# A change to a kernel

A Trainium2 kernel in Tile. Each change is traced through the code before it is run; then its result is given, and at the end why.

## The inputs

The reference program's inputs, by name, type and shape:

~~~text
x: float32 [16, 128, 1024]
ctx_4096: float32 [16, 128, 1024]
g_xattn: float32 [1]
g_ffn: float32 [1]
L0_xattn_Wq: float32 [1024, 1024]
L0_xattn_Wk: float32 [1024, 256]
L0_xattn_Wv: float32 [1024, 256]
L0_xattn_Wo: float32 [1024, 1024]
L0_ffn_W_gate: float32 [2752, 1024]
L0_ffn_W_up: float32 [2752, 1024]
L0_ffn_W_down: float32 [1024, 2752]
~~~

## The kernel

This version passes the check below.

~~~python
import math
from contextlib import ExitStack
import concourse.bass as bass
import concourse.tile as tile
from concourse import bass_isa, mybir
from concourse._compat import with_exitstack
from concourse.bass import ts
from concourse.masks import make_identity
F32 = mybir.dt.float32
F32R = mybir.dt.float32r
AF = mybir.ActivationFunctionType
ALU = mybir.AluOpType
PSUM = bass.MemoryType.PSUM
DRAM = bass.MemoryType.DRAM
P = 128
NTOK = 2048
D = 1024
KT = D // P
FF = 2752
NFT = 22
KV = 8
G = 4
HD = 32
TB = 512
ONES = 16
VW = 2 * HD + ONES
NBLK = NTOK // TB
BPB = TB // P
EPS = 1e-5
SCALE = 1.0 / math.sqrt(HD)
KQ = KT // 2
NGRP = NTOK // (2 * TB)
CHUNKS = (range(0, 8), range(8, 16), range(16, 22))
BANK = {1: "x", 2: "y", 3: "z", 4: "x", 5: "z", 6: "x", 7: "x"}
ORDER = (1, 5, 6, 2, 7, 3, 4)
QUARTERS = ("m6", "m7", "m3", "m4")
MOST, REST, ALL = slice(0, TB // 2), slice(TB // 2, TB), slice(0, TB)
FIRST = ((1, ALL), (2, ALL), (6, MOST), (5, MOST), (7, MOST), (5, REST), (6, REST), (7, REST), (3, ALL), (4, ALL))
LEAD = 20
RATE = 0.99
@with_exitstack
def flamingo_kernel(ctx: ExitStack, tc: tile.TileContext, x, ctxt, gx, gf, wqkv, wo, wgu, wd, out):
    nc = tc.nc
    def pool(name, side=None, space=None):
        kw = {"name": name, "bufs": 1}
        if side:
            kw["side"] = side
        if space:
            kw["space"] = space
        return tc.tile_pool(**kw)
    cst = ctx.enter_context(pool("cst", "left"))
    dr = ctx.enter_context(pool("dr", None, DRAM))
    mA = ctx.enter_context(pool("mA", "right"))
    fx = ctx.enter_context(pool("fx", "right"))
    ident = cst.tile([P, P], F32, name="ident")
    make_identity(nc, ident)
    mhalf = cst.tile([P, 1], F32, name="mhalf")
    nc.gpsimd.memset(mhalf, -0.5)
    gate = cst.tile([P, 2], F32, name="gate")
    nc.sync.dma_start(gate[:, 0:1], gx.partition_broadcast(P))
    nc.sync.dma_start(gate[:, 1:2], gf.partition_broadcast(P))
    tg = cst.tile([P, 3], F32, name="tg")
    nc.scalar.activation(tg[:, 0:2], gate, AF.Tanh)
    nc.vector.tensor_scalar(tg[:, 2:3], tg[:, 1:2], -1.0, None, ALU.mult)
    qd, kd, vd = ([None] * NBLK for _ in range(3))
    for t in range(NBLK):
        qd[t] = dr.tile([KV // 2, 2, HD, 2 * G, TB], F32, name=f"qd{t}")
        kd[t] = dr.tile([2, HD, KV, TB], F32, name=f"kd{t}")
        vd[t] = dr.tile([TB, KV * VW], F32, name=f"vd{t}")
    od, rd, x1d = ([None] * (NTOK // P) for _ in range(3))
    for b in range(NTOK // P):
        od[b] = dr.tile([KV, VW, G, P], F32, name=f"od{b}")
        rd[b] = dr.tile([KV, G, P], F32, name=f"rd{b}")
        x1d[b] = dr.tile([P, D], F32, name=f"x1d{b}")
    hd = [[dr.tile([BPB, P, len(c), 2 * P], F32, name=f"hd{i}{g}") for g in range(NGRP)] for i, c in enumerate(CHUNKS)]
    def f32(a):
        return a.bitcast(F32)
    def split(h, l, src):
        nc.scalar.copy(h, src)
        nc.vector.tensor_tensor(l, src, f32(h), ALU.subtract)
    def mm3(ps, lh, ll, rh, rl, first, last):
        nc.tensor.matmul(ps, lh, rh, start=first, stop=False)
        nc.tensor.matmul(ps, lh, rl, start=False, stop=False)
        nc.tensor.matmul(ps, ll, rh, start=False, stop=last)
    def moments(st, i, half):
        if st is None:
            st = cst.tile([P, 2, 6], F32, name="bst", tag="bst", bufs=2)
        nc.vector.bn_stats(st[:, i, :], half)
        return st
    rs_ = cst.tile([P, NTOK // P], F32, name="rs_")
    nb_ = cst.tile([P, NTOK // P], F32, name="nb_")
    def layernorm(st, b):
        mv = cst.tile([P, 2], F32, name="mv", tag="mv", bufs=2)
        nc.vector.bn_aggr(mv, st)
        ve = cst.tile([P, 1], F32, name="ve", tag="ve", bufs=2)
        nc.vector.tensor_scalar(ve, mv[:, 1:2], EPS, None, ALU.add)
        nm = cst.tile([P, 1], F32, name="nm", tag="nm", bufs=2)
        nc.vector.tensor_scalar(nm, mv[:, 0:1], -1.0, None, ALU.mult)
        rs, nb = rs_[:, b : b + 1], nb_[:, b : b + 1]
        nc.gpsimd.tensor_tensor(rs, ve, mhalf, ALU.pow)
        nc.gpsimd.tensor_tensor(nb, nm, rs, ALU.mult)
        return rs, nb
    def projections(pp, ps_, quarters, hooks):
        seq = [(g, u) for g in range(NGRP) for u in (8, 9, 10, 11, *range(8))]
        ready, at, raws = [], [0], {}
        def room():
            return pp.tile([P, D], F32, name="raw4", tag="raw4", bufs=4)
        def bank():
            return ps_.tile([P, TB], F32, name="mm", tag="mm", bufs=4)
        def wload(i):
            if i < len(seq):
                raws[i] = room()
                nc.sync.dma_start(raws[i], wqkv[seq[i][1]])
        def wsplit():
            i = at[0]
            if i < len(seq):
                wh = pp.tile([P, D], F32R, name="wh", tag="wh", bufs=2)
                wl = pp.tile([P, D], F32R, name="wl", tag="wl", bufs=2)
                split(wh, wl, raws.pop(i))
                ready.append((wh, wl))
                at[0] += 1
                wload(i + 1)
        ctx_, craws = {}, {}
        def ctx_load(g, i):
            if g < NGRP and i < 2 * KQ:
                a, k = divmod(i, KQ)
                craws[i] = room()
                nc.sync.dma_start(
                    craws[i].rearrange("p (k t) -> p k t", k=2),
                    ctxt[ts(k, 2 * P), ts(2 * g + a, TB)].rearrange("(k p) t -> p k t", p=P),
                )
        def ctx_split(g, i):
            if g < NGRP:
                a, k = divmod(i, KQ)
                if k % 2 == 0:
                    n = QUARTERS[2 * a + k // 2]
                    ctx_[g, a, k // 2] = mA.tile([P, 2, KQ, TB], F32R, name=n, tag=n)
                c = ctx_[g, a, k // 2]
                s = slice(2 * (k % 2), 2 * (k % 2) + 2)
                split(c[:, 0, s], c[:, 1, s], craws.pop(i).rearrange("p (k t) -> p k t", k=2))
        xs, xn = {}, {}
        def xn_room():
            e = [
                fx.tile([P, KQ, TB], F32R, name="raw", tag="raw", bufs=2),
                fx.tile([P, KQ, TB], F32R, name="raw", tag="raw", bufs=2),
                fx.tile([P, KQ, TB], F32R, name="sum", tag="sum"),
                fx.tile([P, KQ, TB], F32R, name="sta", tag="sta"),
            ]
            o = [pp.tile([P, KQ, TB], F32R, name=f"xn{i}", tag=f"xn{i}") for i in range(4)]
            return [[z[0:2], z[2:4]] for z in (e, o)]
        def x_load(b):
            xs[b] = room()
            nc.sync.dma_start(xs[b], x[ts(b, P), :])
        def stats(b):
            st = moments(None, 0, xs[b][:, :512])
            layernorm(moments(st, 1, xs[b][:, 512:]), b)
        def normed(b):
            nc.vector.tensor_scalar(xs[b], xs[b], rs_[:, b : b + 1], nb_[:, b : b + 1], ALU.mult, ALU.add)
        def transposed(b):
            x_ = xs.pop(b)
            hl = xn[b // (2 * BPB)][b // BPB % 2]
            for h in range(2):
                pt = bank().rearrange("p (i t) -> p i t", t=P)
                for i in range(4):
                    nc.tensor.transpose(pt[:, i, :], x_[:, ts(4 * h + i, P)], ident)
                split(hl[0][h][:, :, ts(b % BPB, P)], hl[1][h][:, :, ts(b % BPB, P)], pt)
        def evacuate(ps, dst):
            e = pp.tile([P, 2, TB], F32R, name="e", tag="e", bufs=2)
            split(e[:, 0, :], e[:, 1, :], ps)
            nc.sync.dma_start(dst.rearrange("s d h t -> (d h) s t"), f32(e))
        vts = []
        for i in range(2):
            vts.append(pp.tile([P, KV, VW], F32R, name=f"vt{i}"))
            one = cst.tile([P, 1], F32, name=f"one{i}")
            nc.gpsimd.memset(one, 1.0)
            nc.gpsimd.tensor_copy(vts[i][:, :, HD : HD + ONES], one.unsqueeze(2).to_broadcast([P, KV, ONES]))
        def wo_load(i):
            z, k = i // 2, 2 * (i % 2)
            r = KQ * (z % 2) + k
            craws[i] = room()
            nc.sync.dma_start(
                craws[i].rearrange("p (k t) -> p k t", k=2), wo[r : r + 2, :, ts(z // 2, TB)].rearrange("k p d -> p k d")
            )
        def wo_split(i):
            z, k = i // 2, 2 * (i % 2)
            n = QUARTERS[z]
            if k == 0:
                quarters[n] = mA.tile([P, 2, KQ, TB], F32R, name=n, tag=n)
            m = quarters[n]
            split(m[:, 0, k : k + 2], m[:, 1, k : k + 2], craws.pop(i).rearrange("p (k t) -> p k t", k=2))
        todo = {}
        def at_step(g, q, *fns):
            todo.setdefault((g, q), []).extend(fns)
        def step(g, q):
            for fn in todo.pop((g, q), []):
                fn()
        n = 2 * BPB
        QS = 16
        for g in range(NGRP):
            first = g == 0
            for q in (0, 6, 8, 14, 16, 22, 24, 30, 32, 38, 40, 46):
                at_step(g, q, wsplit)
            for b in range(n):
                i = g * n + b
                if first:
                    q = (8, 9, 11, 12, 14, 15, 17, 18)[b]
                    at_step(g, q, lambda i=i: (stats(i), normed(i)))
                    at_step(g, q + 1, lambda i=i: transposed(i))
                    if b + 2 < n:
                        at_step(g, q + 1, lambda i=i: x_load(i + 2))
                else:
                    q = 2 * b
                    at_step(g, q, lambda i=i: normed(i))
                    at_step(g, q + 1, lambda i=i: transposed(i))
                    if b + 2 < n:
                        at_step(g, q + 1, lambda i=i: x_load(i + 2))
            if first:
                for b in range(n):
                    at_step(g, QS + b // 2 * 2 + 2 + b % 2, lambda b=n + b: x_load(b))
                    at_step(g, QS + b // 2 * 2 + 4 + b % 2, lambda b=n + b: (stats(b), xs.pop(b)))
                for i in range(n):
                    at_step(g, QS + 12 + 2 * i, lambda i=i: ctx_load(1, i))
                    at_step(g, QS + 14 + 2 * i if i < n - 1 else QS + 27, lambda i=i: ctx_split(1, i))
                for b in range(2):
                    at_step(g, QS + 30 + b, lambda b=n + b: x_load(b))
            else:
                for i in range(n):
                    at_step(g, QS - 1 + 2 * i, lambda i=i: wo_load(i))
                    at_step(g, QS + 1 + 2 * i, lambda i=i: wo_split(i))
                for q, fns in hooks.items():
                    at_step(g, QS + q, *fns)
        wload(0)
        for i in range(2):
            ctx_load(0, i)
        wsplit()
        for i in range(n):
            ctx_split(0, i)
            ctx_load(0, i + 2)
            if i == n - 3:
                x_load(0)
                x_load(1)
        for g in range(NGRP):
            xn[g] = xn_room()
            q = 0
            wk = []
            for a in range(2):
                for f in range(2):
                    if a == 0:
                        wk.append(ready.pop(0))
                    wh, wl = wk[f]
                    ps = bank()
                    for k in range(KT):
                        if k % 4 == 0:
                            step(g, q)
                            q += 1
                        c = ctx_[g, a, k // 4]
                        mm3(
                            ps, wh[:, ts(k, P)], wl[:, ts(k, P)], c[:, 0, k % 4], c[:, 1, k % 4], k == 0, k == KT - 1
                        )
                        if k == 3:
                            yield
                    evacuate(ps, kd[2 * g + a][:, ts(f, HD // 2)])
                    yield
            wv = []
            for a in range(2):
                acc = [bank() for _ in range(2)]
                acc = [acc[b // 2][:, ts(b % 2, 256)] for b in range(BPB)]
                for h in range(2):
                    if a == 0:
                        wv.append(ready.pop(0))
                    wh, wl = wv[h]
                    c = ctx_[g, a, h]
                    for b in range(BPB):
                        if b % 2 == 0:
                            step(g, q)
                            q += 1
                        for k in range(KQ):
                            s = ts(k, 256)
                            mm3(
                                acc[b], c[:, 0, k, ts(b, P)], c[:, 1, k, ts(b, P)], wh[:, s], wl[:, s],
                                h == k == b % 2 == 0, h == 1 and k == KQ - 1 and b % 2 == 1,
                            )
                        if b % 2:
                            if h == 1:
                                for i in (b - 1, b):
                                    vt = vts[i % 2]
                                    pv = acc[i].rearrange("p (h d) -> p h d", d=HD)
                                    split(vt[:, :, HD + ONES :], vt[:, :, :HD], pv)
                                    nc.sync.dma_start(
                                        vd[2 * g + a][ts(i, P), :], f32(vt).rearrange("p h d -> p (h d)")
                                    )
                            yield
            use = {}
            order = [(f + d, a) for f in (0, 2, 4, 6) for a in range(2) for d in range(2)]
            for f, a in order:
                if f not in use:
                    use[f] = ready.pop(0)
                wh, wl = use[f]
                xh, xl = xn[g][a]
                ps = bank()
                for k in range(KT):
                    h, kk = divmod(k, 4)
                    if kk == 0:
                        step(g, q)
                        q += 1
                    mm3(ps, wh[:, ts(k, P)], wl[:, ts(k, P)], xh[h][:, kk], xl[h][:, kk], k == 0, k == KT - 1)
                    if k == 3:
                        yield
                evacuate(ps, qd[2 * g + a][f // 2, :, ts(f % 2, HD // 2)])
                yield
    def attention(ap, ps_, cells, gap, lags, npr, nq, nb):
        units = [(m, j) for m in range(len(cells)) for j in range(2)]
        ks, vs, qs, ss, pr, mx, ph, pl, po = ({} for _ in range(9))
        done = {}
        later = {}
        def load_k(m):
            if m < len(cells):
                t, c, b = cells[m]
                bt = ts(b, P)
                ks[m] = ap.tile([96, 2, P], F32R, name="ks", tag="ks", bufs=2)
                h = slice(2 * c, 2 * c + 2)
                nc.sync.dma_start(f32(ks[m][:HD]), kd[t][0, :, h, bt])
                nc.sync.dma_start(f32(ks[m][HD:]), kd[t].rearrange("s d h t -> (s d) h t")[:, h, bt])
        def load_v(m):
            if m < len(cells):
                t, c, b = cells[m]
                vs[m] = ap.tile([P, 2, VW], F32R, name="vta", tag="vta", bufs=2)
                nc.sync.dma_start(
                    f32(vs[m]).rearrange("p h d -> p (h d)"), vd[t][ts(b, P), 2 * c * VW : (2 * c + 2) * VW]
                )
        def load_q(n):
            if n < len(units):
                m, j = units[n]
                t, c, b = cells[m]
                qs[n] = ap.tile([96, G, P], F32R, name="qs", tag="qs", bufs=nq)
                src = qd[t][c, :, :, ts(j, G), ts(b, P)]
                nc.sync.dma_start(f32(qs[n][: 2 * HD]), src.rearrange("s d h t -> (s d) h t"))
                nc.sync.dma_start(f32(qs[n][2 * HD :]), src[0])
        def scores(n):
            m, j = units[n]
            ss[n] = ps_.tile([P, TB], F32, name="sc", tag="sc", bufs=nb)
            nc.tensor.matmul(ss[n], ks[m][:, j, :], qs.pop(n), start=True, stop=True)
            load_q(n + nq)
            if j == 1:
                ks.pop(m)
                load_k(m + 2)
        def take(n):
            pr[n] = ap.tile([P, TB], F32, name="pr", tag="pr", bufs=npr)
            nc.scalar.copy(pr[n], ss.pop(n))
            mx[n] = ap.tile([P, TB], F32, name="mx", tag="mx")
            nc.gpsimd.partition_all_reduce(mx[n], pr[n], P, bass_isa.ReduceOp.max)
        def shift(n):
            nc.vector.tensor_tensor(pr[n], pr[n], mx.pop(n), ALU.subtract)
        def expo(n):
            nc.scalar.activation(pr[n], pr[n], AF.Exp, scale=SCALE)
            ph[n] = ap.tile([P, TB], F32R, name="ph", tag="ph", bufs=2)
            nc.scalar.copy(ph[n], pr[n])
        def rest(n):
            pl[n] = ap.tile([P, TB], F32R, name="pl", tag="pl", bufs=2)
            nc.vector.tensor_tensor(pl[n], pr.pop(n), f32(ph[n]), ALU.subtract)
        def gather(n):
            m, j = units[n]
            po[n] = ps_.tile([P, TB], F32, name="av", tag="av", bufs=nb)
            nc.tensor.matmul(po[n][:VW], vs[m][:, j, :], ph.pop(n), start=True, stop=False)
            nc.tensor.matmul(po[n][:VW], vs[m][:, j, :], pl.pop(n), start=False, stop=True)
            if j == 1:
                vs.pop(m)
                load_v(m + 2)
        def leave(n, i):
            m, j = units[n]
            t, c, b = cells[m]
            os_ = ap.tile([VW, G, P], F32, name="os", tag="os", bufs=2)
            copy = nc.vector.tensor_copy if gap == 1 and n % 2 else nc.scalar.copy
            copy(os_.rearrange("p g t -> p (g t)"), po.pop(n)[:VW])
            bb, k = t * BPB + b, 2 * c + j
            nc.sync.dma_start(od[bb][2 * (k % 4) + k // 4], os_)
            done[bb] = done.get(bb, 0) + 1
            if done[bb] == KV:
                rc = ap.tile([P, 32], F32, name="rc", tag="rc", bufs=2)
                def fetch():
                    nc.sync.dma_start(rc, od[bb][:, HD].rearrange("k g (r x) -> k (g r) x", x=32))
                def invert():
                    nc.vector.reciprocal(rc, rc)
                    nc.sync.dma_start(rd[bb].rearrange("k g (r x) -> (k g r) x", x=32), rc)
                later.setdefault(i + gap, []).append(fetch)
                later.setdefault(i + 4 * gap, []).append(invert)
        for n in range(nq):
            if n < 2:
                load_k(n)
            load_q(n)
        for m in range(2):
            load_v(m)
        for _ in range(4):
            yield
        n_units = len(units)
        steps = dict(zip((scores, take, shift, expo, rest, gather, leave), lags))
        order = (gather, scores, take, shift, expo, rest, leave) if gap == 1 else (rest, shift, scores, take, gather, leave, expo)
        last = (n_units - 1) * gap + max(lags)
        i = 0
        while i <= last or later:
            for fn in later.pop(i, []):
                fn()
            for fn in order:
                n = i - steps[fn]
                if n >= 0 and n % gap == 0 and n // gap < n_units:
                    n //= gap
                    if fn is leave:
                        leave(n, i)
                    else:
                        fn(n)
            yield
            i += 1
    fp = mB = psB = None
    def stile(i):
        n = "abc"[i]
        return (fx if i == 0 else fp).tile([P, 2, 2, KQ, P], F32R, name=f"st{n}", tag=f"st{n}")
    class Outer:
        def __init__(self, g):
            self.g = g
            self.raw, self.rr, self.o, self.xr, self.st = ({} for _ in range(5))
        def load(self, i):
            if i >= 2 * BPB:
                return
            b = self.g * 2 * BPB + i
            raw = fx.tile([P, 2, KV, P], F32, name="raw", tag="raw", bufs=2)
            src = od[b].rearrange("(k z) d g t -> z k d (g t)", z=2)
            for i_, d in enumerate((slice(HD + ONES, VW), slice(0, HD))):
                for z in range(2):
                    nc.sync.dma_start(raw[:, i_, ts(z, G)].rearrange("p g t -> p (g t)"), src[z, :, d])
            rr = fx.tile([P, 2, KV, P], F32, name="sum", tag="sum")[:, 0]
            for k in range(KV // 2):
                row = rd[b][2 * k : 2 * k + 2].rearrange("z g t -> (z g t)")
                nc.sync.dma_start(rr[ts(k, HD)].rearrange("p h t -> p (h t)"), row.partition_broadcast(HD))
            self.raw[i], self.rr[i] = raw, rr
        def rows(self, i):
            if i >= 2 * BPB:
                return
            b = self.g * 2 * BPB + i
            self.xr[i] = []
            for j in range(2):
                c = fp.tile([P, TB], F32, name="c", tag="c", bufs=5)
                nc.sync.dma_start(c, x[ts(b, P), ts(j, TB)])
                self.xr[i].append(c)
        def norm(self, i):
            raw = self.raw[i]
            nc.vector.tensor_tensor(raw[:, 0], raw[:, 0], raw[:, 1], ALU.add)
            nc.vector.tensor_tensor(raw[:, 0], raw[:, 0], self.rr.pop(i), ALU.mult)
        def part(self, i):
            raw = self.raw.pop(i)
            o = stile((i + 1) % 3 if i else 0)
            split(o[:, 0].rearrange("p h k t -> p (h k) t"), o[:, 1].rearrange("p h k t -> p (h k) t"), raw[:, 0])
            self.o[i] = o
        def product(self, i, cb, j, before=(None, None)):
            o = self.o[i]
            ps = psB.tile([P, TB], F32, name=f"b{'xz'[j]}", tag=f"b{'xz'[j]}", bufs=2)
            for h in range(2):
                if before[h]:
                    before[h]()
                w = cb[QUARTERS[2 * j + h]]
                for k in range(KQ):
                    mm3(ps, o[:, 0, h, k], o[:, 1, h, k], w[:, 0, k], w[:, 1, k], h == k == 0, h == 1 and k == KQ - 1)
            s = self.xr[i][j]
            nc.vector.scalar_tensor_tensor(s, ps, tg[:, 0:1], s, ALU.mult, ALU.add)
            b = self.g * 2 * BPB + i
            nc.sync.dma_start(x1d[b][:, ts(j, TB)], s)
            self.st[i] = moments(self.st.get(i), j, s)
        def second(self, i, meanwhile=None):
            rs, nb = layernorm(self.st.pop(i), self.g * 2 * BPB + i)
            z = fp.tile([P, 2, TB], F32, name="std", tag="std")
            if meanwhile:
                meanwhile()
            for j in range(2):
                nc.scalar.activation(z[:, j], self.xr[i][j], AF.Identity, bias=nb, scale=rs)
            self.xr[i] = z
        def transposed(self, i, mq):
            z = self.xr.pop(i)
            for q in range(2):
                pt = psB.tile([P, 4, P], F32, name=f"b{'yz'[q]}", tag=f"b{'yz'[q]}", bufs=2)
                for k in range(4):
                    nc.tensor.transpose(pt[:, k, :], z[:, q, ts(k, P)], ident)
                nc.scalar.copy(mq[q, i // BPB][:, :, ts(i % BPB, P)], pt)
    def still(raw, n, eng):
        sb = {}
        a = [[raw[:, i, j] for j in range(2)] for i in range(2)]
        s_ = fx.tile([P, 4, KQ, P], F32, name="sum", tag="sum")
        s1, s2, s3, s4 = (s_[:, i, :n] for i in (1, 0, 2, 3))
        sub, tt = ALU.subtract, eng.tensor_tensor
        def pair(i, names, src):
            k = len(names)
            c = stile(i) if i < 3 else fp.tile([P, 2, 1, KQ, P], F32R, name="std", tag="std")
            split(c[:, 0, :k, :n], c[:, 1, :k, :n], src)
            for i, name in enumerate(names):
                sb[name] = c[:, :, i]
        def first():
            tt(s1, a[1][0], a[1][1], sub)
            tt(s2, s1, a[0][0], sub)
            pair(0, (1, 2), raw[:, 0])
        def second():
            tt(s3, a[0][0], a[1][0], sub)
            tt(s4, a[0][1], s2, ALU.add)
            pair(1, (6, 5), s_[:, 0:2, :n])
        def third():
            pair(2, (7, 3), s_[:, 2:4, :n])
        def fourth():
            pair(3, (4,), raw[:, 1, 1:2])
        return sb, [first, second, third, fourth]
    def product(ps, st, mv, n, start, cols):
        for k in range(n):
            lh, ll, rh, rl = st[:, 0, k], st[:, 1, k], mv[:, 0, k, cols], mv[:, 1, k, cols]
            for i, (l_, r_) in enumerate(((lh, rh), (lh, rl), (ll, rh))):
                nc.tensor.matmul(
                    ps, l_, r_, start=start and k == i == 0, stop=k == n - 1 and i == 2, skip_group_check=not start
                )
    def mtile(name):
        return (mA if name in QUARTERS else mB).tile([P, 2, KQ, TB], F32R, name=name, tag=name)
    class Gated:
        def __init__(self, g, f):
            self.g, self.f, self.n = g, f, KQ
            self.after, self.before = {}, []
        def load(self):
            self.raw = fx.tile([P, 2, 2, KQ, P], F32, name="raw", tag="raw", bufs=2)
            nc.sync.dma_start(self.raw.rearrange("p m h k f -> p m (h k f)"), wgu[self.f].rearrange("m p c -> p m c"))
        def sums(self):
            busy = self.g == 0 or self.f < 2
            return still(self.raw, KQ, nc.vector if busy else nc.gpsimd)
        def begin(self):
            self.c = {}
        def room(self, i):
            self.c[i] = fp.tile([P, TB], F32, name="c", tag="c", bufs=5)
            return self.c[i]
        def store(self, src, half):
            c, i = next((c, self.f - r[0]) for c, r in enumerate(CHUNKS) if self.f in r)
            dst = hd[c][self.g][2 * half : 2 * half + 2, :, i].rearrange("b p t -> p b t")
            nc.sync.dma_start(dst, src.rearrange("p (b t) -> p b t", b=2))
        def done(self, p, ps, cols):
            c = self.c
            tt = nc.vector.tensor_tensor
            if p in (1, 5, 6):
                i = {1: 1, 5: 3, 6: 2}[p]
                if cols in (ALL, MOST):
                    self.room(i)
                nc.scalar.copy(c[i][:, cols], ps)
            elif p == 2:
                tt(c[1], ps, c[1], ALU.add)
            elif p == 7:
                tt(c[3][:, cols], c[3][:, cols], ps, ALU.subtract)
            elif p == 3:
                tt(c[2], ps, c[2], ALU.subtract)
                nc.scalar.activation(c[1], c[1], AF.Silu)
                nc.scalar.activation(c[2], c[2], AF.Silu)
                tt(c[2], c[2], c[3], ALU.mult)
                self.store(c[2], 1)
            else:
                tt(c[1], ps, c[1], ALU.mult)
                self.store(c[1], 0)
    class Down:
        PLACE = {1: (0, 0), 2: (0, 0), 5: (1, 1), 6: (0, 1), 7: (1, 1), 3: (0, 1), 4: (1, 0)}
        FIRST, LAST = (1, 5, 6, 4), (2, 7, 3, 4)
        MINUS = (6, 7)
        def __init__(self, c, p):
            self.c, self.p, self.n = c, p, len(CHUNKS[c]) // 2
            self.after, self.before = {}, []
            self.y = {}
        def load(self):
            self.raw = fx.tile([P, 2 * self.n, 2 * P], F32, name="raw", tag="raw", bufs=2)
            nc.sync.dma_start(self.raw, hd[self.c][self.p // BPB][self.p % BPB])
        def sums(self):
            near = self.p < 2
            return still(
                self.raw.rearrange("p (h k) (m t) -> p m h k t", h=2, m=2), self.n, nc.vector if near else nc.gpsimd
            )
        def row(self, p):
            m, j = self.PLACE[p]
            return 2 * self.p + m, ts(j, TB)
        def fetch(self, p):
            b, cols = self.row(p)
            self.y[self.PLACE[p]] = y = fp.tile([P, TB], F32, name="c", tag="c", bufs=5)
            nc.scalar.dma_start(y, x1d[b][:, cols])
        def begin(self):
            pass
        def done(self, p, ps, _):
            y = self.y[self.PLACE[p]]
            g = tg[:, 2:3] if p in self.MINUS else tg[:, 1:2]
            nc.vector.scalar_tensor_tensor(y, ps, g, y, ALU.mult, ALU.add)
            if p in self.LAST:
                b, cols = self.row(p)
                nc.sync.dma_start(out[ts(b, P), cols] if self.c == len(CHUNKS) - 1 else x1d[b][:, cols], y)
    def run(units, cb, ready, steps):
        fetches = [(u, p) for u in units for p in ORDER if isinstance(u, Down) and p in Down.FIRST]
        slot = {(id(u), p): 7 * i + k for i, u in enumerate(units) for k, p in enumerate(ORDER)}
        for i, u in enumerate(units):
            for fn in u.before:
                fn()
            sb, own = ready, steps
            nxt = units[i + 1] if i + 1 < len(units) else None
            ready, steps = nxt.sums() if nxt else (None, [])
            if i + 2 < len(units):
                units[i + 2].load()
            u.begin()
            bank = {}
            for k, (p, cols) in enumerate(FIRST if i == 0 else [(p, ALL) for p in ORDER]):
                z = BANK[p]
                while fetches and slot[id(fetches[0][0]), fetches[0][1]] <= 7 * i + k + 2:
                    v, q = fetches.pop(0)
                    v.fetch(q)
                fresh = z not in bank
                if fresh:
                    bank[z] = psB.tile([P, TB], F32, name=f"b{z}", tag=f"b{z}", bufs=2)
                product(bank[z][:, cols], sb[p], cb[f"m{p}"], u.n, fresh, cols)
                u.done(p, bank[z][:, cols], cols)
                for fn in u.after.get(k if i == 0 else p, []):
                    fn()
                if own:
                    own.pop(0)()
                elif k in ((4, 7, 8, 9) if i == 0 else (3, 4, 5, 6)) and steps:
                    steps.pop(0)()
                yield
        run.left = ready, steps
    def casts(cb, n):
        def cast(name, src, k=slice(0, KQ), cols=slice(0, TB)):
            if name not in cb or cb[name] is None:
                cb[name] = mtile(name)
            c = cb[name]
            kk = slice(k.start, min(k.stop, n))
            split(c[:, 0, kk, cols], c[:, 1, kk, cols], src[:, kk, cols])
        return cast
    def quarter(mq, i, dtype=F32):
        n = f"q{i // 2}{i % 2}"
        return mq.tile([P, KQ, TB], dtype, name=n, tag=n)
    def premake(units, mq, n, src, made):
        a = []
        def start():
            a.append(quarter(mq, 0))
            nc.sync.dma_start(a[0][:, :n], src(0, 0))
        def add(h, j):
            nc.gpsimd.dma_start(a[0][:, :n], src(h, j), accum_op=ALU.add)
        def keep(name, i, j):
            h, l = quarter(mq, i, F32R), quarter(mq, j, F32R)
            split(h[:, :n], l[:, :n], a[0][:, :n])
            made[name] = dr.tile([P, 2, n, TB], F32, name=name + "d", tag=f"{name}d{made['c']}")
            for k, z in enumerate((h, l)):
                nc.sync.dma_start(made[name][:, k], f32(z[:, :n]))
        units[0].before.append(start)
        units[1].before.append(lambda: add(0, 1))
        units[2].before.append(lambda: add(1, 1))
        units[3].after[1] = [lambda: keep("m6", 1, 2)]
        units[4].before.append(lambda: add(1, 0))
        units[5].after[1] = [lambda: keep("m4", 3, 1)]
    def swap(cb, units, mq, n, src, made):
        q = {}
        def load(i, h, j):
            q[i] = quarter(mq, i)
            nc.sync.dma_start(q[i][:, :n], src(h, j))
        def prefetch():
            load(0, 0, 0)
            load(1, 0, 0)
            load(2, 1, 0)
            load(3, 0, 1)
        def add():
            nc.gpsimd.dma_start(q[1][:, :n], src(0, 1), accum_op=ALU.add)
            nc.gpsimd.dma_start(q[3][:, :n], src(1, 1), accum_op=ALU.add)
        def make(name, i):
            cb[name] = None
            casts(cb, n)(name, q[i])
        def bring(name):
            m = cb[name] = mtile(name)
            nc.sync.dma_start(f32(m[:, :, :n]), made[name])
        units[-3].before.append(prefetch)
        units[-2].before.append(add)
        u = units[-1]
        u.after[1] = [lambda: (make("m1", 0), load(0, 1, 1))]
        u.after[5] = [lambda: make("m5", 1)]
        u.after[6] = [lambda: bring("m6")]
        u.after[2] = [lambda: make("m2", 2)]
        u.after[7] = [lambda: make("m7", 3)]
        u.after[3] = [lambda: make("m3", 0)]
        u.after[4] = [lambda: bring("m4")]
    def outer(g, cb, mq, o, units):
        cast = casts(cb, KQ)
        n = 2 * BPB
        q = {}
        def sums(i):
            cols = slice((i % BPB) * P, (i % BPB + 1) * P)
            if i < BPB:
                cast("m1", q[0, 0], cols=cols)
                cast("m2", q[1, 0], cols=cols)
                return
            a, b, c, d = (q[h, j][:, :, cols] for h, j in ((0, 0), (1, 0), (0, 1), (1, 1)))
            add(a, c)
            if i == n - 1:
                cast("m5", q[0, 0], cols=REST)
            add(c, d)
            if i < n - 2:
                cast("m5", q[0, 0], cols=cols)
                add(a, d)
                add(b, a)
        def add(x_, y):
            nc.vector.tensor_tensor(x_, x_, y, ALU.add)
        four = {"m6": (0, 0), "m7": (0, 1), "m3": (1, 1), "m4": (1, 0)}
        def late(name, cols):
            if cols is not REST:
                cb[name] = None
            cast(name, q[four[name]], cols=cols)
        def last(h, j):
            return q[h, j][:, :, REST]
        o.norm(1)
        o.part(1)
        o.load(2)
        for i in range(n):
            if i + 1 < n:
                o.rows(i + 1)
            if i == n - 2:
                ready, steps = units[0].sums()
            if i >= n - 2:
                steps.pop(0)()
            o.product(i, cb, 0)
            if i == 0:
                pool_ = mq()
                for h in range(2):
                    for j in range(2):
                        q[h, j] = pool_.tile([P, KQ, TB], F32, name=f"q{h}{j}", tag=f"q{h}{j}")
                o.product(i, cb, 1)
            elif i < n - 1:
                o.product(i, cb, 1, (None, lambda: o.transposed(i - 1, q)))
            else:
                o.product(i, cb, 1, (lambda: late("m6", MOST), lambda: o.transposed(i - 1, q)))
            if i < n - 1:
                o.second(i)
                if i + 2 < n:
                    o.norm(i + 2)
                    o.part(i + 2)
                if i:
                    sums(i - 1)
                if i + 3 < n:
                    o.load(i + 3)
                else:
                    units[i + 3 - n].load()
            else:
                o.second(i, lambda: (sums(i - 1), late("m7", MOST)))
        after = units[0].after
        after[1] = [lambda: (o.transposed(n - 1, q), sums(n - 1))]
        after[3] = [lambda: (add(last(0, 0), last(1, 1)), late("m6", REST))]
        after[4] = [lambda: (late("m7", REST), add(last(1, 0), last(0, 0)))]
        after[5] = [lambda: late("m3", ALL)]
        after[6] = [lambda: late("m4", ALL)]
        yield from run(units, cb, ready, steps)
    with ExitStack() as body:
        body.enter_context(tc.manual_schedule())
        cb = {}
        o = Outer(0)
        hooks = {
            26: [lambda: o.load(0)],
            29: [lambda: o.norm(0), lambda: o.part(0), lambda: o.load(1)],
        }
        with (
            pool("att", "left") as att,
            pool("pp", "right") as pp,
            pool("psP", None, PSUM) as psP,
        ):
            pairs = [(t, b) for t in range(2) for b in range(BPB)]
            cells = [(t, c, b) for c in range(2) for t, b in pairs] + [(t, c, b) for t, b in pairs for c in range(2, 4)]
            follow = attention(att, psP, cells, 1, (0, 1, 2, 3, 4, 5, 6), 4, 3, 2)
            due = -LEAD * RATE
            for _ in projections(pp, psP, cb, hooks):
                due += RATE
                while due >= 1:
                    next(follow, None)
                    due -= 1
            for _ in follow:
                pass
        mB = body.enter_context(pool("mB", "right"))
        fp = body.enter_context(pool("fp", "right"))
        psB = body.enter_context(pool("psB", None, PSUM))
        groups = [[Gated(g, f) for f in range(NFT)] for g in range(NGRP)]
        downs = [[Down(c, p) for p in range(NTOK // (2 * P))] for c in range(len(CHUNKS))]
        tail = groups[1] + sum(downs, [])
        for a, b in zip(tail, tail[1:]):
            a.follow = b
        with pool("mq", "left") as mq:
            o.rows(0)
            host = outer(0, cb, lambda: mq, o, groups[0])
            for _ in range(7):
                next(host)
        o = Outer(1)
        with pool("att", "left") as att, pool("psC", None, PSUM) as psC:
            cells = [(t, c, b) for t in (2, 3) for b in range(BPB) for c in range(KV // 2)]
            follow = attention(att, psC, cells, 2, (0, 0, 1, 2, 3, 5, 5), 4, 3, 1)
            for _ in range(len(FIRST) + 7 * (NFT - 3) + 3 - 7):
                next(follow, None)
                next(host)
            for _ in follow:
                pass
        mq = body.enter_context(pool("mq", "left"))
        w = {}
        def fill(z):
            w[z] = quarter(mq, z)
            src = wo[KQ * (z % 2) : KQ * (z % 2) + KQ, :, ts(z // 2, TB)]
            nc.sync.dma_start(w[z], src.rearrange("k p d -> p k d"))
        def turn(z):
            cb[QUARTERS[z]] = None
            casts(cb, KQ)(QUARTERS[z], w[z])
        for z in range(4):
            fill(z)
        u = groups[0][-1]
        u.before.append(lambda: (o.rows(0), o.load(0)))
        u.after[5] = [lambda: o.norm(0)]
        u.after[6] = [lambda: turn(0)]
        u.after[2] = [lambda: (o.part(0), o.load(1))]
        u.after[7] = [lambda: turn(1)]
        u.after[3] = [lambda: turn(2)]
        u.after[4] = [lambda: turn(3)]
        for _ in host:
            pass
        for name in ("m1", "m2", "m5"):
            cb[name] = None
        def part(c):
            def src(h, j):
                n = len(CHUNKS[c]) // 2
                r = CHUNKS[c][0] * P + h * n * P
                return wd[r : r + n * P, ts(j, TB)].rearrange("(k p) d -> p k d", p=P)
            return src
        before = (groups[1], *downs)
        for c in range(len(CHUNKS)):
            n, made = len(CHUNKS[c]) // 2, {"c": c}
            premake(groups[1][1 + 6 * c :], mq, n, part(c), made)
            swap(cb, before[c], mq, n, part(c), made)
        for _ in outer(1, cb, lambda: mq, o, tail):
            pass
def kernel(**inputs):
    import numpy as np
    import concourse.bacc as bacc
    from concourse.bass_utils import run_bass_kernel_spmd as run
    c = np.ascontiguousarray
    w = {k[3:]: np.asarray(v) for k, v in inputs.items() if k.startswith("L0_")}
    def units(a):
        return c(a.reshape(KT, P, -1, P).transpose(2, 1, 0, 3).reshape(-1, P, D))
    def heads(a):
        return c(a.reshape(D, -1, 8, HD).transpose(0, 1, 3, 2).reshape(D, -1))
    def padded(a):
        return np.concatenate([a, np.zeros((NFT * P - FF, D), np.float32)])
    gu = np.stack([units(c(padded(w[k]).T)) for k in ("ffn_W_gate", "ffn_W_up")], axis=1)
    wv = w["xattn_Wv"].reshape(2, 4, P, 256).transpose(0, 2, 1, 3).reshape(2, P, D)
    arrays = {
        "in_x": c(np.asarray(inputs["x"]).reshape(NTOK, D)),
        "in_ctxt": c(np.asarray(inputs["ctx_4096"]).reshape(NTOK, D).T),
        "in_gx": c(np.asarray(inputs["g_xattn"]).reshape(1)),
        "in_gf": c(np.asarray(inputs["g_ffn"]).reshape(1)),
        "in_wqkv": np.concatenate([units(heads(w["xattn_Wq"])), units(heads(w["xattn_Wk"])), wv]),
        "in_wo": c(w["xattn_Wo"].reshape(2, KV // 2, G, HD, D).transpose(0, 2, 1, 3, 4).reshape(KV, P, D)),
        "in_wgu": gu,
        "in_wd": padded(c(w["ffn_W_down"].T)),
    }
    nc = bacc.Bacc("TRN2", target_bir_lowering=False, num_devices=1)
    args = [nc.dram_tensor(k, a.shape, mybir.dt.from_np(a.dtype), kind="ExternalInput").ap() for k, a in arrays.items()]
    args.append(nc.dram_tensor("out_x", (NTOK, D), F32, kind="ExternalOutput").ap())
    with tile.TileContext(nc, schedule_with_timeline_sim=True) as tc:
        flamingo_kernel(tc, *args)
    r = run(nc, [arrays], core_ids=[0])
    return r.results[0]["out_x"].reshape(16, P, D)
~~~

## The check

Each version is built for the chip and then run in the instruction-level simulator with its race detector on. The run must end, and the outputs must be finite and agree with the reference within bounds. A version can fail by a data race, a semaphore race, a deadlock, NaN or inf, wrong values, a read of memory that it has not written, or a refusal by the build. The simulator fills memory that was never written with NaN and refuses most reads of bytes that still belong to an earlier tile. Tile gives a tile its slot at its first write; tiles of one tag take their slots in the order in which the code first writes them, while other ready work may be reordered; a deadlock over slots is found when the kernel is built. The race detector takes semaphore waits and drains, with what follows from them, as order. Queue order serves between TensorE's matmuls and transposes, except in the row-tile case below; on another engine it does not order a compute instruction's write after an earlier compute instruction's read, whatever the distance. It also counts as data races, when nothing orders them, two engines on one PSUM bank and 32-partition quadrant, reads included; two matmuls from different row tiles of one tiling mode into one bank and quadrant; and two Pool instructions in which different Q7 cores both read or both write the same 16 partitions, the cores being counted from each operand's start partition. A wait on an engine's compute instruction covers its earlier compute instructions. Most reads of SBUF or PSUM bytes last written under another tensor's name are refused, padding included.

## Change 1, to the kernel above

~~~diff
--- before.py
+++ after.py
@@ -36,8 +36,9 @@
 QUARTERS = ("m6", "m7", "m3", "m4")
 MOST, REST, ALL = slice(0, TB // 2), slice(TB // 2, TB), slice(0, TB)
 FIRST = ((1, ALL), (2, ALL), (6, MOST), (5, MOST), (7, MOST), (5, REST), (6, REST), (7, REST), (3, ALL), (4, ALL))
-LEAD = 20
-RATE = 0.99
+LEAD = 24
+RATE = 1.04
+AHEAD = 4
 @with_exitstack
 def flamingo_kernel(ctx: ExitStack, tc: tile.TileContext, x, ctxt, gx, gf, wqkv, wo, wgu, wd, out):
     nc = tc.nc
@@ -57,11 +58,12 @@
     mhalf = cst.tile([P, 1], F32, name="mhalf")
     nc.gpsimd.memset(mhalf, -0.5)
     gate = cst.tile([P, 2], F32, name="gate")
-    nc.sync.dma_start(gate[:, 0:1], gx.partition_broadcast(P))
-    nc.sync.dma_start(gate[:, 1:2], gf.partition_broadcast(P))
+    nc.scalar.dma_start(gate[:, 0:1], gx.partition_broadcast(P))
+    nc.scalar.dma_start(gate[:, 1:2], gf.partition_broadcast(P))
     tg = cst.tile([P, 3], F32, name="tg")
-    nc.scalar.activation(tg[:, 0:2], gate, AF.Tanh)
-    nc.vector.tensor_scalar(tg[:, 2:3], tg[:, 1:2], -1.0, None, ALU.mult)
+    def gates():
+        nc.scalar.activation(tg[:, 0:2], gate, AF.Tanh)
+        nc.vector.tensor_scalar(tg[:, 2:3], tg[:, 1:2], -1.0, None, ALU.mult)
     qd, kd, vd = ([None] * NBLK for _ in range(3))
     for t in range(NBLK):
         qd[t] = dr.tile([KV // 2, 2, HD, 2 * G, TB], F32, name=f"qd{t}")
@@ -100,31 +102,38 @@
         nc.gpsimd.tensor_tensor(rs, ve, mhalf, ALU.pow)
         nc.gpsimd.tensor_tensor(nb, nm, rs, ALU.mult)
         return rs, nb
-    def projections(pp, ps_, quarters, hooks):
+    def projections(pp, early, ps_, quarters, hooks):
         seq = [(g, u) for g in range(NGRP) for u in (8, 9, 10, 11, *range(8))]
         ready, at, raws = [], [0], {}
-        def room():
+        def room(g=1):
+            if g == 0:
+                return early.tile([P, D], F32, name="first", tag="first", bufs=8)
             return pp.tile([P, D], F32, name="raw4", tag="raw4", bufs=4)
         def bank():
             return ps_.tile([P, TB], F32, name="mm", tag="mm", bufs=4)
+        def pieces(i):
+            return (slice(0, D // 2), slice(D // 2, D)) if i == 0 else (slice(0, D),)
         def wload(i):
             if i < len(seq):
                 raws[i] = room()
-                nc.sync.dma_start(raws[i], wqkv[seq[i][1]])
+                for s in pieces(i):
+                    nc.sync.dma_start(raws[i][:, s], wqkv[seq[i][1]][:, s])
         def wsplit():
             i = at[0]
             if i < len(seq):
                 wh = pp.tile([P, D], F32R, name="wh", tag="wh", bufs=2)
                 wl = pp.tile([P, D], F32R, name="wl", tag="wl", bufs=2)
-                split(wh, wl, raws.pop(i))
+                for s in pieces(i):
+                    split(wh[:, s], wl[:, s], raws[i][:, s])
+                raws.pop(i)
                 ready.append((wh, wl))
                 at[0] += 1
-                wload(i + 1)
+                wload(i + AHEAD)
         ctx_, craws = {}, {}
         def ctx_load(g, i):
             if g < NGRP and i < 2 * KQ:
                 a, k = divmod(i, KQ)
-                craws[i] = room()
+                craws[i] = room(g)
                 nc.sync.dma_start(
                     craws[i].rearrange("p (k t) -> p k t", k=2),
                     ctxt[ts(k, 2 * P), ts(2 * g + a, TB)].rearrange("(k p) t -> p k t", p=P),
@@ -148,8 +157,8 @@
             ]
             o = [pp.tile([P, KQ, TB], F32R, name=f"xn{i}", tag=f"xn{i}") for i in range(4)]
             return [[z[0:2], z[2:4]] for z in (e, o)]
-        def x_load(b):
-            xs[b] = room()
+        def x_load(b, g=0):
+            xs[b] = room(g)
             nc.sync.dma_start(xs[b], x[ts(b, P), :])
         def stats(b):
             st = moments(None, 0, xs[b][:, :512])
@@ -196,49 +205,52 @@
                 fn()
         n = 2 * BPB
         QS = 16
+        T0 = (11, 12, 13, 14, 16, 17, 18, 19)
         for g in range(NGRP):
-            first = g == 0
             for q in (0, 6, 8, 14, 16, 22, 24, 30, 32, 38, 40, 46):
                 at_step(g, q, wsplit)
-            for b in range(n):
-                i = g * n + b
-                if first:
-                    q = (8, 9, 11, 12, 14, 15, 17, 18)[b]
-                    at_step(g, q, lambda i=i: (stats(i), normed(i)))
-                    at_step(g, q + 1, lambda i=i: transposed(i))
-                    if b + 2 < n:
-                        at_step(g, q + 1, lambda i=i: x_load(i + 2))
+            for i in range(n):
+                b = g * n + i
+                if g == 0:
+                    q = T0[i]
+                    at_step(0, q - 3, lambda b=b: stats(b))
+                    at_step(0, q - 1, lambda b=b: normed(b))
+                    at_step(0, q, lambda b=b: transposed(b), lambda b=b: x_load(n + b))
+                    at_step(0, q + 4, lambda b=b: (stats(n + b), xs.pop(n + b)))
                 else:
-                    q = 2 * b
-                    at_step(g, q, lambda i=i: normed(i))
-                    at_step(g, q + 1, lambda i=i: transposed(i))
-                    if b + 2 < n:
-                        at_step(g, q + 1, lambda i=i: x_load(i + 2))
-            if first:
-                for b in range(n):
-                    at_step(g, QS + b // 2 * 2 + 2 + b % 2, lambda b=n + b: x_load(b))
-                    at_step(g, QS + b // 2 * 2 + 4 + b % 2, lambda b=n + b: (stats(b), xs.pop(b)))
+                    q = 2 * i + 2
+                    at_step(1, q - 2, lambda b=b: normed(b))
+                    at_step(1, q, lambda b=b: transposed(b))
+                    if i + 3 < n:
+                        at_step(1, q, lambda b=b: x_load(b + 3, 1))
+            if g == 0:
+                at_step(0, 5, gates)
                 for i in range(n):
-                    at_step(g, QS + 12 + 2 * i, lambda i=i: ctx_load(1, i))
-                    at_step(g, QS + 14 + 2 * i if i < n - 1 else QS + 27, lambda i=i: ctx_split(1, i))
-                for b in range(2):
-                    at_step(g, QS + 30 + b, lambda b=n + b: x_load(b))
+                    at_step(0, QS + 12 + 2 * i, lambda i=i: ctx_load(1, i))
+                    at_step(0, QS + 14 + 2 * i if i < n - 1 else QS + 27, lambda i=i: ctx_split(1, i))
+                for i in range(3):
+                    at_step(0, QS + 29 + i, lambda b=n + i: x_load(b, 1))
             else:
                 for i in range(n):
-                    at_step(g, QS - 1 + 2 * i, lambda i=i: wo_load(i))
-                    at_step(g, QS + 1 + 2 * i, lambda i=i: wo_split(i))
+                    at_step(1, QS - 1 + 2 * i, lambda i=i: wo_load(i))
+                    at_step(1, QS + 1 + 2 * i, lambda i=i: wo_split(i))
                 for q, fns in hooks.items():
-                    at_step(g, QS + q, *fns)
+                    at_step(1, QS + q, *fns)
         wload(0)
-        for i in range(2):
+        for i in range(KQ):
             ctx_load(0, i)
+        wload(1)
+        for i in range(KQ, n):
+            ctx_load(0, i)
+        wload(2)
+        wload(3)
         wsplit()
-        for i in range(n):
+        for i in range(KQ):
             ctx_split(0, i)
-            ctx_load(0, i + 2)
-            if i == n - 3:
-                x_load(0)
-                x_load(1)
+        for b in range(KQ):
+            x_load(b)
+        for i in range(KQ, n):
+            at_step(0, i - KQ + 1, lambda i=i: ctx_split(0, i), lambda i=i: x_load(i))
         for g in range(NGRP):
             xn[g] = xn_room()
             q = 0
@@ -752,22 +764,23 @@
             26: [lambda: o.load(0)],
             29: [lambda: o.norm(0), lambda: o.part(0), lambda: o.load(1)],
         }
-        with (
-            pool("att", "left") as att,
-            pool("pp", "right") as pp,
-            pool("psP", None, PSUM) as psP,
-        ):
+        with pool("pp", "right") as pp, pool("psP", None, PSUM) as psP:
             pairs = [(t, b) for t in range(2) for b in range(BPB)]
             cells = [(t, c, b) for c in range(2) for t, b in pairs] + [(t, c, b) for t, b in pairs for c in range(2, 4)]
-            follow = attention(att, psP, cells, 1, (0, 1, 2, 3, 4, 5, 6), 4, 3, 2)
-            due = -LEAD * RATE
-            for _ in projections(pp, psP, cb, hooks):
-                due += RATE
-                while due >= 1:
-                    next(follow, None)
-                    due -= 1
-            for _ in follow:
-                pass
+            with pool("early", "left") as early:
+                host = projections(pp, early, psP, cb, hooks)
+                for _ in range(LEAD):
+                    next(host)
+            with pool("att", "left") as att:
+                follow = attention(att, psP, cells, 1, (0, 1, 2, 3, 4, 5, 6), 4, 3, 2)
+                due = 0
+                for _ in host:
+                    due += RATE
+                    while due >= 1:
+                        next(follow, None)
+                        due -= 1
+                for _ in follow:
+                    pass
         mB = body.enter_context(pool("mB", "right"))
         fp = body.enter_context(pool("fp", "right"))
         psB = body.enter_context(pool("psB", None, PSUM))
~~~

### Trace

1. The diff, hunk by hunk.
 - `LEAD` 20→24, `RATE` 0.99→1.04, new `AHEAD = 4`.
 - The gate DMAs move to the scalar queue. The `tg` computation becomes `gates()`.
 - `projections` gains `early`. `room(g)` picks tag "first" (8 bufs) for g 0, else "raw4" (4 bufs, unchanged).
 - `pieces` halves weight 0. `wsplit` ends in `wload(i + AHEAD)` instead of `wload(i + 1)`.
 - `ctx_load` and `x_load` pass g to `room`.
 - The step table changes: `T0`, three x tiles ahead in group 1, and a new preamble.
 - Pool `early` (left) lives for 24 host yields, then `att` (left) opens.

2. Space. "first" is 8 × 4096 = 32768 B.
 - `att`: ks 2048, vta 1280, qs 6144, pr 8192, mx 2048, ph 4096, pl 4096, os 4096, rc 256, together 32252–32256.
 - First phase: cst about 1120, mA 65536, fx 32768, pp 16384+16384+32768+8192+5120 = 78848, early 32768. The sum is 211040 B, against about 208 KiB.
 - The unchanged later phase has cst 1120, mA 65536, fx 32768, mB 49152, fp 30720, mq 32768 = 212064 B, which is more. It fits.

3. Does `early` close while still in use? Each group has 48 steps and 48 yields, and yield j follows step j-1. After `LEAD` = 24 nexts, steps 0..23 are traced. The last uses are `x_load(15)` at step 19 and `stats(15), xs.pop(15)` at 19+4 = 23. Nothing of tag "first" is touched after the close.

4. Slots of "first".
 - c0..c7 fill 8. Four are split, then x0..x3 load.
 - Steps 1..4 each split c4..c7 before x4..x7.
 - Step 11 runs `transposed(0)`, then `x_load(8)`; step 16 runs `transposed(4)`, then x12.
 - There are never more than 8 live, and each release precedes its reuse.

5. Context and xn readiness. The a=1 K products start at step 4. c4, c5 are split at steps 1, 2; c6, c7 at 3, 4, before `ctx_[0,1,1]` is used at step 5. For Q, a=0 at step 16 needs blocks 0..3 (transposed at 11..14), and a=1 at step 20 needs 4..7 (16..19). Both hold.

6. Attention's DRAM reads. Its first tick comes after yield 25. `qd[0][0]` and `qd[1][0]` are evacuated by yield 24. Unit 16 (c=1) is loaded near yield 42, while c=1 is written by 32. `od[0]` is full at unit 35, i=41, and inverted at i=45. `o.load(0)` at group-1 step 42 comes after i is about 63. This closes on the counts.

7. PSUM tag mm. Two accumulators plus two transpose banks make at most 4 in V steps 11..14. The previous transpose pair has its `split` traced earlier, so four suffice when slots come from whichever is free.

8. Tag "raw4", 4 bufs: does look-ahead of four weights leave room for others? Preamble: w0..w3 load, and `wsplit()` reads w0 and loads w4. Live: w1..w4. Later wsplits:
 - step 0: split w1, load w5
 - 6: w2, w6
 - 8: w3, w7
 - 14: w4, w8
 - 16: w5, w9
 - 22: w6, w10
 - 24: w7, w11
 After step 24 the live tiles are w8, w9, w10, w11: all four slots.

9. Step 28 (`QS + 12`): `ctx_load(1, 0)` calls `room(1)`, so tag raw4. No slot is free, and its DMA holds the sync queue. Is that already fatal? The next release is split w8 at step 30, on ScalarE/VectorE. It needs w8 (loaded earlier) and work before step 30. `e` has 2 bufs, and only evacuation 29 has its store behind the blocked DMA. Scores 0 and 1 have their qs loads from tick 1. So split w8 runs and c0 gets its slot.

10. Step 30 in order: `wsplit` (split w8, load w12), `ctx_split(1,0)`, `ctx_load(1,1)`. w12 must wait for a slot, and `ctx_split(1,0)` frees c0's, so w12 takes it. Live: w9..w12. c1 blocks.

11. Step 32: `wsplit` splits w9, which frees a slot, and c1 loads. w13 queues. `ctx_split(1,1)` frees c1, and w13 takes that slot. Live: w10, w11, w12, w13. `ctx_load(1,2)`, also at QS+16 = 32, finds no slot.

12. What releases one next? `ctx_split(1,2)` stands at QS+14+4 = 34. Its `nc.scalar.copy` reads c2, so it waits for the c2 DMA. The DMA waits for the release of one of w10..w13. The earliest of those splits is w10's, in the `wsplit` of step 38, behind `ctx_split(1,2)` on ScalarE and VectorE. The body is under `tc.manual_schedule()`, so the cycle is: scalar copy of c2 → c2 DMA → w10 slot → scalar copy of w10, queued behind the first copy.

13. Could moving split w10 ahead break it? w10's `wh` needs the slot of w8's `wh` (2 bufs). Weight 8 is f=4, used by TensorE up to step 37. Attention's matmuls sit between, and `load_q` for units from the ticks after step 32 queues behind the blocked c2 on sync. Those units' scores, three ticks later, precede step 37 on TensorE. TensorE therefore stops too, and the cycle stands either way.

14. Why the earlier form held: `wload(i + 1)` kept one weight outstanding, leaving three raw4 slots for context and x tiles. Now weights alone fill the tag until the sequence runs out.

15. Remaining places. The gate DMAs write `gate` before `gates()` at step 5, and outside `gates()` `tg` is first read much later. The halves of w0 cover 0..1023. Neither is a fault.

16. Weighing: space, pool lifetime and data order close. The raw4 cycle at steps 32–38 of group 0 is certain by count, and would be met while slots are assigned. The forecast is a deadlock over slots, found at the build.

Verdict before the run: it deadlocks (chance of passing: 4 in 100).

### Result

The version deadlocked.

~~~text
DeadlockException: Deadlock detected!
Tile raw4_1253 (needed by I-1254, InstDMACopy from kernel.py::137) is waiting for a slot of tag 'raw4' (without tag= or offset=, a tile's tag is its name) of pool 'pp' (bufs=4); all of that tag's slots are held by raw4_1052, raw4_1183, raw4_1249, raw4_991.
Tile av_1376 (needed by I-1377, InstMatmult from kernel.py::376) is waiting for a slot of tag 'av' (without tag= or offset=, a tile's tag is its name) of pool 'psP' (bufs=2); all of that tag's slots are held by av_1298, av_1337.
If the tiles on a line above must be live at the same time, raise bufs= for their tag or give some of them another tag.
  line 869, in kernel: with tile.TileContext(nc, schedule_with_timeline_sim=True) as tc:
~~~

## Trying a fix

Step 12 found it: raw4_1253, at I-1254, is c2's tile. The holders raw4_991, raw4_1052, raw4_1183 and raw4_1249 fit w10 to w13. The wait for av_1376 follows. Lookahead must taper before step 28; `pp` has no space for a fifth slot.

~~~diff
--- before.py
+++ after.py
@@ -40,4 +40,5 @@
 RATE = 1.04
 AHEAD = 4
+DEEP = 10
 @with_exitstack
 def flamingo_kernel(ctx: ExitStack, tc: tile.TileContext, x, ctxt, gx, gf, wqkv, wo, wgu, wd, out):
@@ -129,5 +130,8 @@
                 ready.append((wh, wl))
                 at[0] += 1
-                wload(i + AHEAD)
+                if i + AHEAD <= DEEP:
+                    wload(i + AHEAD)
+                elif i >= DEEP:
+                    wload(i + 1)
         ctx_, craws = {}, {}
         def ctx_load(g, i):
~~~

Weights 4 to 10 load four ahead, later ones one ahead, each index once. At step 28 w8, w9, w10 and c0 fill four slots. At group 0's end w13 and three x tiles fit. Group 1 never holds more than one weight and three other tiles, so every raw4 request follows the release it needs. Space is unchanged. A fault hidden in the new attention lead or the early pool remains possible, but the counts favour a pass. Chance of passing: 84 in 100.

The patched version passed the check.

The run confirms that with `DEEP = 10` the build finds no slot cycle and that the check passes; the patched version was not run on a chip. The patch cures the fault, giving up the four-deep lookahead from weight 11 on. "Lookahead must taper before step 28" is too strict: by step 9 a full tag there only delays c0. By the counts `DEEP = 11`, which still loads w11 at step 24 and requests no weight at steps 30, 32 and 38, would also do, though it was not run. No other place needs mending.

## Why change 1 failed

The deciding rule, that a tile gets its slot at its first write and that a slot cycle is found at the build, comes from the check's text and the message. Before the change, `wload(i + 1)` protected these lines: with one weight outstanding, three of the four slots stayed free for context and x tiles.

On a chip. The build stops while the instructions are being ordered, so no program exists and nothing reaches a chip.

The trace in hindsight. Step 12 decided it, and the counts of steps 8 to 11 hold. Steps 9 to 12 rely on each queue keeping the written order under `tc.manual_schedule()`, whose code is not printed; the deadlock bears that out. The pass of the patched version settles that the space, the lifetime of `early` and the data order of steps 2 to 7 meet the check.

To carry over. When a prefetch distance is raised on a tag shared with other loads, count live tiles at each request, and check that the next release does not stand behind a reader of the tile being requested.
